# A change to a kernel

A Trainium2 kernel in Tile for eight cores. Each change is traced through the code before it is run; then its result is given, and at the end why.

## The inputs

From the reference program:

~~~python
kernel_name = 'mk_decoder_postln_d1_seqx_r2_5411ae'
~~~

The reference program's inputs, by name, type and shape, before any split over the cores:

~~~text
x: bfloat16 [8, 512, 512]
ctx_768: bfloat16 [8, 512, 384]
L0_attn_ln_gamma: bfloat16 [512]
L0_attn_ln_beta: bfloat16 [512]
L0_attn_w_qkv: bfloat16 [512, 3072]
L0_attn_w_out: bfloat16 [1024, 512]
L0_attn_log_temp: bfloat16 [1]
L0_xattn_Wq: bfloat16 [512, 512]
L0_xattn_bq: bfloat16 [512]
L0_xattn_Wk: bfloat16 [384, 512]
L0_xattn_bk: bfloat16 [512]
L0_xattn_Wv: bfloat16 [384, 512]
L0_xattn_bv: bfloat16 [512]
L0_xattn_Wo: bfloat16 [512, 512]
L0_xattn_bo: bfloat16 [512]
L0_ffn_W_fc: bfloat16 [2048, 512]
L0_ffn_b_fc: bfloat16 [2048]
L0_ffn_A_fc: bfloat16 [16, 512]
L0_ffn_B_fc: bfloat16 [2048, 16]
L0_ffn_W_proj: bfloat16 [512, 2048]
L0_ffn_b_proj: bfloat16 [512]
L0_ffn_A_proj: bfloat16 [16, 2048]
L0_ffn_B_proj: bfloat16 [512, 16]
~~~

## The kernel

This version passes the check below.

~~~python
from concourse import mybir
import concourse.bass as bass
from concourse.masks import make_identity
from concourse.replica_groups import get_cc_xor_peer_info
F32 = mybir.dt.float32
BF = mybir.dt.bfloat16
F16 = mybir.dt.float16
I32 = mybir.dt.int32
A = mybir.AluOpType
AF = mybir.ActivationFunctionType
AX = mybir.AxisListType
RG = [list(range(8))]
NCORE = ("core_a", "core_b", "hbm")
OFF = 1536.0
POTC = float.fromhex("0x1.fffffcp+0") / 127.0
def input_shard_spec():
    return {
        "x": (NCORE, None, None),
        "ctx_768": (NCORE, None, None),
        "L0_ffn_W_fc": (NCORE, None),
        "L0_ffn_B_fc": (NCORE, None),
        "L0_ffn_W_proj": (None, NCORE),
        "L0_ffn_A_proj": (None, NCORE),
    }
def kernel(tc, ins, outs):
    nc = tc.nc
    V, S, G, PE, SP = nc.vector, nc.scalar, nc.gpsimd, nc.tensor, nc.sync
    out = outs[0]
    import contextlib
    with contextlib.ExitStack() as es:
        P = es.enter_context(tc.sbuf_pool(name="const", bufs=1))
        W = es.enter_context(tc.sbuf_pool(name="work", bufs=2))
        psA = es.enter_context(tc.psum_pool(name="psA", bufs=2))
        psB = es.enter_context(tc.psum_pool(name="psB", bufs=4))
        def pa(dt=F32, shape=(128, 2, 512)):
            return psA.tile(list(shape), dt, name="pa", tag="pa")
        def pb(dt=F32, shape=(128, 512)):
            return psB.tile(list(shape), dt, name="pb", tag="pb")
        def const(shape, dt, name):
            return P.tile(shape, dt, name=name)
        idf = const([128, 128], F32, "idf")
        make_identity(nc, idf[:])
        idb = const([128, 128], BF, "idb")
        idh = const([128, 128], F16, "idh")
        G.tensor_copy(idb[:], idf[:])
        G.tensor_copy(idh[:], idf[:])
        ones = const([128, 128], BF, "ones")
        V.memset(ones[:], 1.0)
        c129 = const([128, 1], BF, "c129")
        V.memset(c129[:], 129.0)
        eps = const([128, 1], F32, "eps")
        V.memset(eps[:], 1e-5)
        mhalf = const([128, 4], F32, "mhalf")
        V.memset(mhalf[:], -0.5)
        S.preload_act_table_set("natural_log_exp_and_others")
        xs = const([128, 4, 512], BF, "xs")
        SP.dma_start(out=xs[:], in_=ins["x"][0].rearrange("(t p) d -> p t d", p=128))
        gbr = const([8, 128], BF, "gbr")
        S.dma_start(out=gbr[0:4, :], in_=ins["L0_attn_ln_gamma"].rearrange("(k p) -> k p", p=128))
        S.dma_start(out=gbr[4:8, :], in_=ins["L0_attn_ln_beta"].rearrange("(k p) -> k p", p=128))
        lt = const([128, 1], BF, "lt")
        S.dma_start(out=lt[:], in_=ins["L0_attn_log_temp"][:].partition_broadcast(128))
        AR = es.enter_context(tc.tile_pool(name="arena", bufs=1))
        def at(kb, shape, dt, name):
            return AR.tile(shape, dt, name=name, offset=int(kb * 1024))
        wqkv = at(0, [128, 4, 3072], BF, "wqkv")
        wv_ = ins["L0_attn_w_qkv"].rearrange("(k p) n -> p k n", p=128)
        pid = SP.partition_id()
        wsl = at(116, [128, 4, 384], BF, "wsl")
        SP.dma_start(out=wsl[:], in_=wv_[:, :, bass.ds(pid * 384, 384)])
        for c in range(3):
            SP.dma_start(out=wqkv[:, :, c * 1024:(c + 1) * 1024], in_=wv_[:, :, c * 1024:(c + 1) * 1024])
        raw = [at(24 + 16 * i, [128, 8, 512], F32, f"raw{i}") for i in range(3)]
        wout = at(112, [128, 8, 512], BF, "wout")
        def sc(name, n=1):
            return const([128, n], F32, name)
        def pot(dst, src, mul=None):
            if mul is not None:
                V.tensor_scalar(dst, src, mul, 1e-8, A.mult, A.max)
                V.tensor_scalar(dst, dst, POTC, None, A.mult)
            else:
                V.tensor_scalar(dst, src, 1e-8, POTC, A.max, A.mult)
            V.tensor_scalar(dst.bitcast(I32), dst.bitcast(I32), 0x7F800000, None, A.bitwise_and)
        def warm(p, n, rhs=None):
            for _ in range(n):
                mm = PE.matmul(p, lhsT=idb[:], rhs=xs[:, 0, :] if rhs is None else rhs, start=True, stop=True)
                if rhs is None:
                    tc.keep_in_program_order(mm)
        nbar = [0]
        def xpart(src, k, name):
            dst = sc(name, k)
            p = pa(F32, (128, 8, 128)) if k > 4 else pb(F32, (128, 4, 128))
            for i in range(k):
                PE.matmul(p[:, i, :], lhsT=src[:, i:i + 1].to_broadcast([128, 128]), rhs=idf[:], start=True, stop=True)
            V.tensor_reduce(dst[:], p[:, 0:k, :], AX.X, A.max)
            return dst
        def gmax(src, k, nwarm=0):
            nbar[0] += 1
            nm = f"gm{nbar[0]}"
            mine = xpart(src, k, nm + "m")
            if nwarm:
                warm(pb()[:], nwarm)
            ev = const([128, 8, k], F32, nm + "e")
            with tc.collective(replica_groups=RG, shared_outs=[ev[:]], sems=1) as cc:
                (recv,) = cc.sems
                cc.remote_dma_broadcast_einops(ev[:], mine[:], remote_sem=recv, repeat="R p f -> S p R f")
                cc.wait_inc(recv, 16, acquire=[ev[:]])
            dst = sc(nm, k)
            V.tensor_reduce(dst[:], ev[:].rearrange("p r k -> p k r"), AX.X, A.max)
            return dst
        junk = const([128, 2048], BF, "junk")
        def absmax(dst, src, eng=None):
            V.tensor_reduce(dst, src, AX.XY if len(src.shape) == 3 else AX.X, A.max, apply_absolute_value=True)
        def posmax(dst, src):
            V.tensor_scalar(junk[:, 0:src.free_size()], src, 1.0, 0.0, A.mult, A.max, accum_out=dst)
        def ln_stats(src, tag, tiles, act=False):
            n = len(tiles)
            st = W.tile([128, n, 6], F32, name="st", tag=f"st{n}")
            mv = const([128, n, 2], F32, tag + "mv")
            rs = const([128, n], F32, tag + "rs")
            for i, t in enumerate(tiles):
                V.bn_stats(st[:, i, :], src(t))
                V.bn_aggr(mv[:, i, :], st[:, i, :])
            if act:
                S.activation(rs[:], mv[:, :, 1], AF.Ln, bias=eps[:])
                S.activation(rs[:], rs[:], AF.Exp, scale=-0.5)
            else:
                G.tensor_scalar(rs[:], mv[:, :, 1], 1e-5, None, A.add)
                G.tensor_tensor(rs[:], rs[:], mhalf[:, 0:n], A.pow)
            return rs, mv[:, :, 0]
        pg = pb(BF, (128, 8))
        PE.transpose(pg[:], gbr[:], idb[0:8, 0:8])
        gcol = const([128, 8], F32, "gcol")
        V.tensor_copy(gcol[:], pg[:])
        gm_ = sc("gm_", 2)
        V.tensor_reduce(gm_[:], gcol[:].rearrange("p (a k) -> p a k", a=2), AX.X, A.max, apply_absolute_value=True)
        gmx = xpart(gm_, 2, "gmx")
        gsc = sc("gsc", 2)
        pot(gsc[:], gmx[:])
        V.tensor_scalar(gsc[:], gsc[:], 12582912.0, None, A.mult)
        for i in range(2):
            V.tensor_scalar(gcol[:, 4 * i:4 * i + 4], gcol[:, 4 * i:4 * i + 4], gsc[:, i:i + 1], gsc[:, i:i + 1], A.add, A.subtract)
        xh = at(104, [128, 4, 512], F32, "xh")
        for t in range(4):
            rs, mu = ln_stats(lambda t: xs[:, t, :], f"ln0{t}", [t], act=True)
            last = V.tensor_scalar(xh[:, t, :], xs[:, t, :], mu, rs[:], A.subtract, A.mult)
        loc = sc("loc", 2)
        with tc.issue_after(last.ins):
            absmax(loc[:, 1:2], wsl[:])
        h = at(96, [128, 4, 512], F32, "h")
        hm = sc("hm", 4)
        for k in range(4):
            p = pb()
            for t in range(4):
                PE.transpose(p[:, t * 128:(t + 1) * 128], xh[:, t, k * 128:(k + 1) * 128], idf[:])
            S.activation(h[:, k, :], p[:], AF.Identity, bias=gcol[:, 4 + k:5 + k], scale=gcol[:, k:k + 1])
            absmax(hm[:, k:k + 1], h[:, k, :])
        V.tensor_reduce(loc[:, 0:1], hm[:], AX.X, A.max)
        g0 = gmax(loc, 2, 10)
        s_hw = sc("s_hw", 2)
        pot(s_hw[:], g0[:, 0:2])
        s_h, s_w = s_hw[:, 0:1], s_hw[:, 1:2]
        i_hw = sc("i_hw", 2)
        V.reciprocal(i_hw[:], s_hw[:])
        i_h = i_hw[:, 0:1]
        bigw = sc("bigw")
        V.tensor_scalar(bigw[:], s_w, 12582912.0, None, A.mult)
        wosl = at(119, [128, 512], BF, "wosl")
        G.tensor_copy(wosl[0:1, 0:1], s_h[0:1])
        first = SP.dma_start(out=wosl[:], in_=ins["L0_attn_w_out"][bass.ds(pid * 128, 128), :])
        with tc.issue_after(first.ins):
            wfc = const([128, 2, 512], BF, "wfc")
            SP.dma_start(out=wfc[:], in_=ins["L0_ffn_W_fc"].rearrange("(t p) i -> p t i", p=128))
            wpj = const([128, 4, 256], BF, "wpj")
            SP.dma_start(out=wpj[:], in_=ins["L0_ffn_W_proj"].rearrange("(t p) f -> p t f", p=128))
            ctx = const([128, 4, 384], BF, "ctx")
            SP.dma_start(out=ctx[:], in_=ins["ctx_768"][0].rearrange("(t p) d -> p t d", p=128))
            Wk = const([128, 3, 512], BF, "Wk")
            Wv = const([128, 3, 512], BF, "Wv")
            Wq = const([128, 4, 512], BF, "Wq")
            Wo = const([128, 4, 512], BF, "Wo")
            for t, n in ((Wk, "Wk"), (Wv, "Wv"), (Wq, "Wq"), (Wo, "Wo")):
                SP.dma_start(out=t[:], in_=ins["L0_xattn_" + n].rearrange("(k p) n -> p k n", p=128))
            afc = const([16, 512], BF, "afc")
            SP.dma_start(out=afc[:], in_=ins["L0_ffn_A_fc"][:])
            apj = const([16, 256], BF, "apj")
            SP.dma_start(out=apj[:], in_=ins["L0_ffn_A_proj"][:])
            bfc = const([128, 2, 16], BF, "bfc")
            SP.dma_start(out=bfc[:], in_=ins["L0_ffn_B_fc"].rearrange("(t p) r -> p t r", p=128))
            bpj = const([128, 4, 16], BF, "bpj")
            SP.dma_start(out=bpj[:], in_=ins["L0_ffn_B_proj"].rearrange("(t p) r -> p t r", p=128))
            def colvec(name, nt, tag):
                t = const([128, nt], BF, tag)
                with nc.allow_non_contiguous_dma(reason="small bias vectors"):
                    SP.dma_start(out=t[:], in_=ins[name].rearrange("(t p) -> p t", p=128))
                return t, const([128, nt], F32, tag + "f")
            bqb, bqf = colvec("L0_xattn_bq", 4, "bq")
            bkb, bkf = colvec("L0_xattn_bk", 4, "bk")
            bvb, _ = colvec("L0_xattn_bv", 4, "bv")
            bfcb, bfcf = colvec("L0_ffn_b_fc", 16, "bfcv")
            bob = const([128, 512], BF, "bob")
            bpb = const([128, 512], BF, "bpb")
            SP.dma_start(out=bob[:], in_=ins["L0_xattn_bo"][:].partition_broadcast(128))
            SP.dma_start(out=bpb[:], in_=ins["L0_ffn_b_proj"][:].partition_broadcast(128))
        hT = at(112, [128, 4, 512], BF, "hT")
        for k in range(4):
            t16 = W.tile([128, 512], F16, name="h16", tag="t16")
            V.tensor_scalar(t16[:], h[:, k, :], i_h, OFF - 0.5 + 2.0 ** -9, A.mult, A.add)
            V.tensor_scalar(hT[:, k, :], t16[:], OFF, None, A.subtract)
        def transpose4(src, ident, nk, post):
            for k in range(nk):
                p = pb(BF, (128, 512))
                for t in range(4):
                    PE.transpose(p[:, t * 128:(t + 1) * 128], src[:, t, k * 128:(k + 1) * 128], ident[:])
                post(k, p)
        one = sc("one")
        V.memset(one[:], 1.0)
        nbigw = sc("nbigw")
        V.tensor_scalar(nbigw[:], bigw[:], -1.0, None, A.mult)
        for c in range(6):
            for k in range(4):
                wsl_ = wqkv[:, k, c * 512:(c + 1) * 512]
                if c < 4:
                    V.tensor_scalar(wsl_, wsl_, bigw[:], nbigw[:], A.add, A.add)
                else:
                    jk = junk[:].bitcast(F32)[:, (k % 2) * 512:(k % 2) * 512 + 512]
                    G.tensor_scalar(jk, wsl_, one[:], bigw[:], A.mult, A.add)
                    G.tensor_scalar(wsl_, jk, one[:], nbigw[:], A.mult, A.add)
        rm = sc("rm", 12)
        for i in (0, 1):
            for j in range(0, 8, 2):
                p = pa()
                for u in range(2):
                    c0 = i * 1024 + (j + u) * 128
                    for k in range(4):
                        PE.matmul(p[:, u, :], lhsT=wqkv[:, k, c0:c0 + 128], rhs=hT[:, k, :], start=k == 0, stop=k == 3)
                S.activation(raw[i][:, j:j + 2, :], p[:], AF.Identity)
                absmax(rm[:, i * 4 + j // 2:i * 4 + j // 2 + 1], raw[i][:, j:j + 2, :])
        for t in range(4):
            p = pa()
            for u in range(2):
                c0 = 2048 + u * 512
                for k in range(4):
                    PE.matmul(p[:, u, :], lhsT=hT[:, k, t * 128:(t + 1) * 128], rhs=wqkv[:, k, c0:c0 + 512], start=k == 0, stop=k == 3)
            S.activation(raw[2][:, 2 * t:2 * t + 2, :], p[:], AF.Identity)
            absmax(rm[:, 8 + t:9 + t], raw[2][:, 2 * t:2 * t + 2, :])
        rml = sc("rml", 4)
        absmax(rml[:, 1:2], wosl[:])
        absmax(rml[:, 2:3], wfc[:])
        absmax(rml[:, 3:4], wpj[:])
        V.tensor_reduce(rml[:, 0:1], rm[:], AX.X, A.max)
        g1 = gmax(rml, 4)
        s_q = sc("s_q")
        pot(s_q[:], g1[:, 0:1], s_h)
        i_q = sc("i_q")
        V.reciprocal(i_q[:], s_q[:])
        c1 = sc("c1")
        V.tensor_tensor(c1[:], s_h, i_q[:], A.mult)
        QT = at(72, [128, 8, 512], BF, "QT")
        KT = at(80, [128, 8, 512], BF, "KT")
        VV = at(88, [128, 8, 512], BF, "VV")
        offt = const([128, 1], F32, "offt")
        V.memset(offt[:], OFF - 0.5 + 2.0 ** -11)
        for j in range(8):
            for i, dst in ((0, QT), (1, KT)):
                t16 = W.tile([128, 512], F16, name="t16", tag=f"q16{i}")
                e = V if j == 0 else G
                e.tensor_scalar(t16[:], raw[i][:, j, :], c1[:], offt[:], A.mult, A.add)
                e.tensor_scalar(dst[:, j, :], t16[:], 1.0, -OFF, A.mult, A.add)
        for j in range(0, 8, 2):
            t16 = W.tile([128, 2, 512], F16, name="v16", tag="v16")
            G.tensor_scalar(t16[:], raw[2][:, j:j + 2, :], c1[:], offt[:], A.mult, A.add)
            G.tensor_scalar(VV[:, j:j + 2, :], t16[:], 1.0, -OFF, A.mult, A.add)
        s_wo = sc("s_wo")
        pot(s_wo[:], g1[:, 1:2])
        i_wo = sc("i_wo")
        V.reciprocal(i_wo[:], s_wo[:])
        nbo = sc("nbo")
        V.tensor_scalar(nbo[:], s_wo[:], -OFF, None, A.mult)
        SP.dma_start(out=wout[:], in_=ins["L0_attn_w_out"].rearrange("(k p) n -> p k n", p=128))
        offr = sc("offr")
        V.memset(offr[:], OFF)
        for f, b in ((bqf, bqb), (bkf, bkb), (bfcf, bfcb)):
            G.tensor_copy(f[:], b[:])
        tmp = sc("tmp")
        S.activation(tmp[:], lt[:], AF.Exp)
        tmi = const([128, 1], I32, "tmi")
        V.tensor_scalar(tmi[:], tmp[:], 4096.0, -0.4999, A.mult, A.add)
        V.tensor_copy(tmp[:], tmi[:])
        dsc = sc("dsc")
        V.tensor_tensor(dsc[:], s_q[:], s_q[:], A.mult)
        V.tensor_scalar(dsc[:], dsc[:], tmp[:], 32.0 / 4096.0, A.mult, A.mult)
        Y = [at(16 * g, [128, 4, 4, 512], F16, f"Y{g}") for g in range(4)]
        ym = sc("ym", 16)
        for hp in range(8):
            g, hh = divmod(2 * hp, 4)
            for mt in range(4):
                pt = pa()
                for e in range(2):
                    o = e * 64
                    PE.matmul(pt[:, e, :], lhsT=KT[o:o + 64, hp, mt * 128:(mt + 1) * 128], rhs=QT[o:o + 64, hp, :], start=True, stop=True)
                S.activation(Y[g][:, hh:hh + 2, mt, :], pt[:], AF.Identity, scale=1.0 / 32.0)
            for e in range(2):
                yi = Y[g][:, hh + e, :, :].rearrange("p m n -> p (m n)").bitcast(I32)
                ab = W.tile([128, 1024], I32, name="ab", tag="ab")
                V.tensor_scalar(ab[:], yi, 0x7FFF7FFF, None, A.bitwise_and)
                posmax(ym[:, 2 * hp + e:2 * hp + e + 1], ab[:].bitcast(F16))
        ctxT = at(104, [128, 3, 512], BF, "ctxT")
        transpose4(ctx, idb, 3, lambda k, p: S.activation(ctxT[:, k, :], p[:], AF.Identity))
        KX = const([128, 4, 512], BF, "KX")
        VX = const([128, 4, 512], BF, "VX")
        for j in range(4):
            p = pb()
            for k in range(3):
                PE.matmul(p[:], lhsT=Wk[:, k, j * 128:(j + 1) * 128], rhs=ctxT[:, k, :], start=k == 0, stop=k == 2)
            S.activation(KX[:, j, :], p[:], AF.Identity, bias=bkf[:, j:j + 1])
            p = pb()
            for k in range(3):
                PE.matmul(p[:], lhsT=ctxT[:, k, j * 128:(j + 1) * 128], rhs=Wv[:, k, :], start=k == 0, stop=k == 2)
            S.activation(VX[:, j, :], p[:], AF.Identity)
        bx = const([128, 512], F32, "bx")
        p = pb()
        for k in range(4):
            PE.matmul(p[:], lhsT=bvb[:, k:k + 1].to_broadcast([128, 128]), rhs=Wo[:, k, :], start=k == 0, stop=False)
        PE.matmul(p[:], lhsT=ones[0:1, :], rhs=bob[0:1, :], start=False, stop=True)
        S.activation(bx[:], p[:], AF.Identity)
        yml = sc("yml")
        V.tensor_reduce(yml[:], ym[:], AX.X, A.max)
        g2 = gmax(yml, 1)
        s_d = sc("s_d")
        pot(s_d[:], g2[:], dsc[:])
        i_d = sc("i_d")
        V.reciprocal(i_d[:], s_d[:])
        c3 = sc("c3")
        V.tensor_tensor(c3[:], dsc[:], i_d[:], A.mult)
        eb = sc("eb")
        V.tensor_scalar(eb[:], s_d[:], -(OFF + 127.0), None, A.mult)
        pc = pb(F32, (128, 8))
        for j in range(8):
            for mt in range(4):
                PE.matmul(pc[:, j:j + 1], lhsT=VV[:, 2 * mt + j // 4, (j % 4) * 128:(j % 4) * 128 + 128], rhs=c129[:], start=mt == 0, stop=mt == 3)
        ncor = sc("ncor", 8)
        V.tensor_scalar(ncor[:], pc[:], -1.0, None, A.mult)
        am = sc("am", 16)
        EB = [y[:].bitcast(BF) for y in Y]
        sums = {}
        def expo(i):
            g, hh = divmod(i, 4)
            ps = sums[i] = pb(F32, (128, 4))
            yv = Y[g][:, hh, :, :].rearrange("p m n -> p (m n)")
            ev_ = EB[g][:, hh, :, :]
            (G if i >= 2 else V).tensor_scalar(yv, yv, c3[:], offt[:], A.mult, A.add)
            S.activation(ev_.rearrange("p m n -> p (m n)"), yv, AF.Exp, bias=eb[:], scale=s_d[:])
            for nt in range(4):
                for mt in range(4):
                    PE.matmul(ps[:, nt:nt + 1], lhsT=ev_[:, mt, nt * 128:(nt + 1) * 128], rhs=ones[:, 0:1], start=mt == 0, stop=mt == 3)
        def norm(i):
            g, hh = divmod(i, 4)
            rnb = W.tile([128, 4], BF, name="rnb", tag="rnb")
            with nc.allow_low_precision("softmax reciprocal in bf16"):
                V.reciprocal(rnb[:], sums[i][:])
            p = pb()
            for c in range(4):
                PE.matmul(p[:, c * 128:(c + 1) * 128], lhsT=rnb[:, c:c + 1].to_broadcast([128, 128]), rhs=idb[:], start=True, stop=True)
            rb = W.tile([128, 512], BF, name="rb", tag="rb")
            r = S.activation(rb[:], p[:], AF.Identity)
            ev_ = EB[g][:, hh, :, :]
            (G if i in (9, 11, 13) else V).tensor_tensor(ev_, ev_, rb[:].unsqueeze(1).to_broadcast([128, 4, 512]), A.mult)
            return r
        def amax(i):
            posmax(am[:, i:i + 1], EB[i // 4][:, i % 4, :, :].rearrange("p m n -> p (m n)"))
        for i in range(16):
            expo(i)
            if i:
                norm(i - 1)
            if i > 1:
                amax(i - 2)
        last_r = norm(15)
        amax(14)
        amax(15)
        with tc.issue_after(last_r.ins):
            for k in range(0, 8, 2):
                t16 = W.tile([128, 2, 512], F16, name="w16", tag="v16")
                S.activation(t16[:], wout[:, k:k + 2, :], AF.Identity, bias=offr[:], scale=i_wo[:])
                S.activation(wout[:, k:k + 2, :], t16[:], AF.Identity, bias=nbo[:], scale=s_wo[:])
        aml = sc("aml")
        V.tensor_reduce(aml[:], am[:], AX.X, A.max)
        g3 = gmax(aml, 1)
        s_a = sc("s_a")
        pot(s_a[:], g3[:])
        i_a = sc("i_a")
        V.reciprocal(i_a[:], s_a[:])
        aoff = sc("aoff")
        V.memset(aoff[:], 128.5 + 2.0 ** -10)
        O = at(96, [128, 8, 512], F32, "O")
        om = sc("om", 8)
        for hp in range(8):
            g, hh = divmod(2 * hp, 4)
            for e in range(2):
                ev_ = EB[g][:, hh + e, :, :].rearrange("p m n -> p (m n)")
                k = "VVPAVVPVAVPVVAPV"[2 * hp + e]
                if k == "P":
                    G.tensor_scalar(ev_, ev_, i_a[:], aoff[:], A.mult, A.add)
                elif k == "A":
                    S.activation(ev_, ev_, AF.Identity, bias=aoff[:], scale=i_a[:])
                else:
                    V.tensor_scalar(ev_, ev_, i_a[:], aoff[:], A.mult, A.add)
            p = pb()
            for mt in range(4):
                for e in range(2):
                    hd = (2 * hp + e) * 64
                    PE.matmul(p[e * 64:e * 64 + 64, :], lhsT=VV[:, 2 * mt + hd // 512, hd % 512:hd % 512 + 64], rhs=EB[g][:, hh + e, mt, :], start=mt == 0, stop=mt == 3)
            S.activation(O[:, hp, :], p[:], AF.Identity, bias=ncor[:, hp:hp + 1])
            absmax(om[:, hp:hp + 1], O[:, hp, :])
        oml = sc("oml")
        V.tensor_reduce(oml[:], om[:], AX.X, A.max)
        g4 = gmax(oml, 1, 9)
        s_aq = sc("s_aq")
        V.tensor_tensor(s_aq[:], s_a[:], s_q[:], A.mult)
        s_o = sc("s_o")
        pot(s_o[:], g4[:], s_aq[:])
        i_o = sc("i_o")
        V.reciprocal(i_o[:], s_o[:])
        c5 = sc("c5")
        V.tensor_tensor(c5[:], s_aq[:], i_o[:], A.mult)
        OB = at(64, [128, 8, 512], BF, "OB")
        for j in range(0, 8, 2):
            t16 = W.tile([128, 2, 512], F16, name="o16", tag="v16")
            if j < 4:
                V.tensor_scalar(t16[:], O[:, j:j + 2, :], c5[:], offt[:], A.mult, A.add)
                V.tensor_scalar(OB[:, j:j + 2, :], t16[:], 1.0, -OFF, A.mult, A.add)
            else:
                S.activation(t16[:], O[:, j:j + 2, :], AF.Identity, bias=offt[:], scale=c5[:])
                (V if j < 6 else G).tensor_scalar(OB[:, j:j + 2, :], t16[:], 1.0, -OFF, A.mult, A.add)
        pm = sc("pm", 4)
        pp = [pa(), pa()]
        def oproj(t, k):
            return PE.matmul(pp[t // 2][:, t % 2, :], lhsT=OB[:, k, t * 128:(t + 1) * 128], rhs=wout[:, k, :], start=k == 0, stop=k == 7)
        for k in range(8):
            for t in range(2):
                oproj(t, k)
        for t in range(2, 4):
            for k in range(8):
                last_o = oproj(t, k)
        for t in range(4):
            absmax(pm[:, t:t + 1], pp[t // 2][:, t % 2, :])
        fsc = sc("fsc", 2)
        V.tensor_scalar(fsc[:], g1[:, 2:4], 1.0 / 127.0, None, A.mult)
        fin = sc("fin", 2)
        V.reciprocal(fin[:], fsc[:])
        fin2 = sc("fin2", 2)
        V.tensor_scalar(fin2[:], fin[:], 2.0, None, A.mult)
        fnb = sc("fnb", 2)
        V.tensor_scalar(fnb[:], fsc[:], -OFF, None, A.mult)
        wfc16 = wfc[:].bitcast(F16)
        G.tensor_scalar(wfc16, wfc[:], fin[:, 0:1], offr[:], A.mult, A.add)
        wpj16 = wpj[:].bitcast(F16)
        G.tensor_scalar(wpj16, wpj[:], fin[:, 1:2], offr[:], A.mult, A.add)
        with tc.issue_after(last_o.ins):
            p = pb(BF, (128, 1024))
            for t in range(2):
                PE.transpose(p[0:16, t * 128:(t + 1) * 128], bfc[:, t, :], idb[:])
            for t in range(4):
                PE.transpose(p[0:16, 256 + t * 128:256 + (t + 1) * 128], bpj[:, t, :], idb[:])
            bfcT = const([16, 256], BF, "bfcT")
            bpjT = const([16, 512], BF, "bpjT")
            V.tensor_scalar(bfcT[:], p[0:16, 0:256], fin2[0:16, 0:1], None, A.mult)
            V.tensor_scalar(bpjT[:], p[0:16, 256:768], fin2[0:16, 1:2], None, A.mult)
            wfT = const([128, 4, 256], BF, "wfT")
            wpT = const([128, 2, 512], BF, "wpT")
            for i2 in range(2):
                p = pb(F32, (128, 2, 256))
                for i in range(2):
                    ib = i2 * 2 + i
                    PE.matmul(p[:, i, :], lhsT=afc[:, ib * 128:(ib + 1) * 128], rhs=bfcT[:], start=i == 0, stop=False, skip_group_check=True)
                    for t in range(2):
                        PE.matmul(p[:, i, t * 128:(t + 1) * 128], lhsT=wfc16[:, t, ib * 128:(ib + 1) * 128], rhs=idh[:], start=False, stop=True, skip_group_check=True)
                S.activation(wfT[:, i2 * 2:i2 * 2 + 2, :], p[:], AF.Identity, bias=fnb[:, 0:1], scale=fsc[:, 0:1])
            for fb in range(2):
                p = pb()
                PE.matmul(p[:], lhsT=apj[:, fb * 128:(fb + 1) * 128], rhs=bpjT[:], start=True, stop=False, skip_group_check=True)
                for t in range(4):
                    PE.matmul(p[:, t * 128:(t + 1) * 128], lhsT=wpj16[:, t, fb * 128:(fb + 1) * 128], rhs=idh[:], start=False, stop=True, skip_group_check=True)
                S.activation(wpT[:, fb, :], p[:], AF.Identity, bias=fnb[:, 1:2], scale=fsc[:, 1:2])
        pml = sc("pml")
        V.tensor_reduce(pml[:], pm[:], AX.X, A.max)
        g5 = gmax(pml, 1)
        s_y = sc("s_y")
        pot(s_y[:], g5[:], s_o[:])
        i_y = sc("i_y")
        V.reciprocal(i_y[:], s_y[:])
        c6 = sc("c6")
        V.tensor_tensor(c6[:], s_o[:], i_y[:], A.mult)
        res = const([128, 4, 512], F32, "res")
        x1 = at(96, [128, 4, 512], BF, "x1")
        x1T = at(100, [128, 4, 512], BF, "x1T")
        QX = at(104, [128, 4, 512], BF, "QX")
        OX = at(108, [128, 4, 512], BF, "OX")
        x2 = at(112, [128, 4, 512], BF, "x2")
        x2T = at(116, [128, 4, 512], BF, "x2T")
        WFT = at(32, [128, 8, 1024], BF, "WFT")
        WPT = at(48, [128, 8, 1024], BF, "WPT")
        for dst, src in ((WFT, wfT), (WPT, wpT)):
            with tc.collective(replica_groups=RG, shared_outs=[dst[:]], sems=1) as cc:
                (recv,) = cc.sems
                cc.remote_dma_broadcast_einops(dst[:], src[:].rearrange("p a b -> p (a b)"), remote_sem=recv, repeat="R p f -> S p R f")
                cc.wait_inc(recv, 16, acquire=[dst[:]])
        blocks = [(0, 2), (2, 2)]
        HT = [at(72 + 8 * b, [128, 16, 256], BF, f"HT{b}") for b in range(2)]
        def norm_T(src, bT, t0, n, tag, add):
            for t in range(t0, t0 + n):
                rs, mu = ln_stats(lambda t: res[:, t, :], f"{tag}{t}", [t], act=src is x1)
                V.tensor_scalar(src[:, t, :], res[:, t, :], mu, rs[:], A.subtract, A.mult)
                p = pb(BF, (128, 4, 128))
                for k in range(4):
                    PE.transpose(p[:, k, :], src[:, t, k * 128:(k + 1) * 128], idb[:])
                if src is x1 and t0 == 0:
                    S.activation(bT[:, :, t * 128:(t + 1) * 128], p[:], AF.Identity)
                else:
                    V.tensor_copy(bT[:, :, t * 128:(t + 1) * 128], p[:])
                nb = W.tile([128, 1], F32, name="nb", tag="nb")
                G.tensor_scalar(nb[:], mu, -1.0, rs[:], A.mult, A.mult)
                G.tensor_scalar(res[:, t, :], res[:, t, :], rs[:], nb[:], A.mult, A.add)
                G.tensor_tensor(res[:, t, :], res[:, t, :], add, A.add)
        r16 = junk[:].bitcast(F16).rearrange("p (t d) -> p t d", t=4)
        for t in range(4):
            S.activation(r16[:, t, :], pp[t // 2][:, t % 2, :], AF.Identity, bias=offt[:], scale=c6[:])
        warm(pb()[:], 10, r16[:, 0, :].bitcast(BF))
        for b, (t0, n) in enumerate(blocks):
            c0, cn = t0 * 128, n * 128
            for t in range(t0, t0 + n):
                V.scalar_tensor_tensor(res[:, t, :], r16[:, t, :], s_y[:], xs[:, t, :], A.mult, A.add)
            norm_T(x1, x1T, t0, n, f"ln1{b}", bx[:])
            for j in range(4):
                p = pb()
                for k in range(4):
                    PE.matmul(p[:, 0:cn], lhsT=Wq[:, k, j * 128:(j + 1) * 128], rhs=x1T[:, k, c0:c0 + cn], start=k == 0, stop=k == 3)
                if b == 0 and j % 2:
                    S.activation(QX[:, j, c0:c0 + cn], p[:, 0:cn], AF.Identity, bias=bqf[:, j:j + 1])
                else:
                    V.tensor_scalar(QX[:, j, c0:c0 + cn], p[:, 0:cn], bqf[:, j:j + 1], None, A.add)
        last_exp = None
        EX = {}
        def xexp(b, g):
            nonlocal last_exp
            t0, n = blocks[b]
            c0, cn = t0 * 128, n * 128
            E = EX[b, g] = at(8 * g, [128, 4, 4, cn], BF, f"E{b}{g}")
            for hh in range(0, 4, 2):
                for m2 in range(2):
                    pt = pa(F32, (128, 2, 2, 256))
                    if b == 0:
                        warm(pt[:, 0, :, :].rearrange("p a b -> p (a b)"), 1, r16[:, 0, :].bitcast(BF))
                    for u in range(2):
                        mt = m2 * 2 + u
                        for e in range(2):
                            o = (hh + e) * 32
                            PE.matmul(pt[:, e, u, 0:cn], lhsT=KX[o:o + 32, g, mt * 128:(mt + 1) * 128], rhs=QX[o:o + 32, g, c0:c0 + cn], start=True, stop=True, tile_position=(o, 0))
                    last_exp = S.activation(E[:, hh:hh + 2, 2 * m2:2 * m2 + 2, :].rearrange("p a b c -> p a (b c)"), pt[:, :, :, 0:cn].rearrange("p a b c -> p a (b c)"), AF.Exp, scale=32.0 ** -0.5)
        def xav(b, g):
            t0, n = blocks[b]
            c0, cn = t0 * 128, n * 128
            E = EX[b, g]
            p = pb(F32, (128, 2, 256))
            for w in (1, 0):
                for mt in range(4):
                    for hh in range(4):
                        o = hh * 32
                        lhs = ones[:, 0:32] if w else VX[:, mt, g * 128 + o:g * 128 + o + 32]
                        PE.matmul(p[o:o + 32, w, 0:cn], lhsT=lhs, rhs=E[:, hh, mt, :], start=mt == 0, stop=mt == 3, tile_position=(0, o))
            rx = W.tile([128, 256], F32, name="rx", tag="rb")
            V.reciprocal(rx[:, 0:cn], p[:, 1, 0:cn])
            V.tensor_tensor(OX[:, g, c0:c0 + cn], p[:, 0, 0:cn], rx[:, 0:cn], A.mult)
        every = [at(8 * t, [128, 8, 512], BF, f"every{t}") for t in range(4)]
        ov = out.rearrange("b (t p) d -> t p b d", p=128)
        y = at(96, [128, 4, 512], BF, "y")
        def to_rank0(cc, t):
            recv = cc.sems[t]
            for arm in tc.SwitchCoreId([mybir.EngineType.Pool], n=128):
                r = arm.logical % 8
                to = get_cc_xor_peer_info(arm.logical, r)
                cc.remote_dma(every[t][:, r, :], y[:, t, :], remote_sem=recv, pid=to.peer_pid, routing_id=to.peer_routing_id, dma_engine_mask=to.peer_dma_mask)
                if r == 0:
                    incs = [bin(get_cc_xor_peer_info(arm.logical ^ q, q).peer_dma_mask).count("1") for q in range(8)]
                    cc.wait_inc(recv, sum(incs), acquire=[every[t][:]])
        def pre(b):
            t0, n = blocks[b]
            for t in range(t0, t0 + n):
                p = pb()
                for k in range(4):
                    PE.matmul(p[:], lhsT=OX[:, k, t * 128:(t + 1) * 128], rhs=Wo[:, k, :], start=k == 0, stop=k == 3)
                V.tensor_tensor(res[:, t, :], res[:, t, :], p[:], A.add)
        def pren(b):
            t0, n = blocks[b]
            norm_T(x2, x2T, t0, n, f"ln2{b}", bpb[:])
        def fc(b, f0, f1):
            t0, n = blocks[b]
            c0, cn = t0 * 128, n * 128
            for f in range(f0, f1):
                p = pb()
                for k in range(4):
                    w0 = k * 256 + (f % 2) * 128
                    PE.matmul(p[:, 0:cn], lhsT=WFT[:, f // 2, w0:w0 + 128], rhs=x2T[:, k, c0:c0 + cn], start=k == 0, stop=k == 3)
                if b == 0:
                    V.tensor_scalar(HT[b][:, f, :], p[:, 0:cn], bfcf[:, f:f + 1], None, A.add)
                else:
                    S.activation(HT[b][:, f, :], p[:, 0:cn], AF.Gelu, bias=bfcf[:, f:f + 1])
        def proj(t):
            b, i = divmod(t, 2)
            p = pb()
            for f in range(16):
                PE.matmul(p[:], lhsT=HT[b][:, f, i * 128:(i + 1) * 128], rhs=WPT[:, f // 2, (f % 2) * 512:(f % 2) * 512 + 512], start=f == 0, stop=f == 15)
            return p
        def fin(t, p):
            V.tensor_tensor(res[:, t, :], res[:, t, :], p[:], A.add)
            rs, mu = ln_stats(lambda t: res[:, t, :], f"ln3{t}", [t])
            V.tensor_scalar(y[:, t, :], res[:, t, :], mu, rs[:], A.subtract, A.mult)
        for g in range(4):
            xexp(0, g)
            if g:
                xav(0, g - 1)
        xexp(1, 0)
        xav(0, 3)
        xexp(1, 1)
        pre(0)
        pren(0)
        xav(1, 0)
        fc(0, 0, 4)
        xexp(1, 2)
        xav(1, 1)
        fc(0, 4, 10)
        xexp(1, 3)
        xav(1, 2)
        fc(0, 10, 16)
        xav(1, 3)
        with tc.issue_after(last_exp.ins):
            for f in range(0, 16, 4):
                S.activation(HT[0][:, f:f + 4, :], HT[0][:, f:f + 4, :], AF.Gelu)
            pre(1)
            p0 = proj(0)
            pren(1)
            fin(0, p0)
            fin(1, proj(1))
            fc(1, 0, 16)
        with tc.collective(replica_groups=RG, shared_outs=[e[:] for e in every], sems=4) as cc:
            for t in range(4):
                if t > 1:
                    fin(t, proj(t))
                to_rank0(cc, t)
                SP.dma_start(out=ov[t], in_=every[t][:], cond=pid == 0)
~~~

## The check

Each version is built for the chip and then run in the instruction-level simulator with its race detector on. The run must end, and the outputs must be finite and agree with the reference within bounds. A version can fail by a data race, a semaphore race, a deadlock, NaN or inf, wrong values, a read of memory that it has not written, or a refusal by the build. The simulator fills memory that was never written with NaN and refuses most reads of bytes that still belong to an earlier tile. Tile gives a tile its slot at its first write; tiles of one tag take their slots in the order in which the code first writes them, while other ready work may be reordered; a deadlock over slots is found when the kernel is built.

## Change 1, to the kernel above

~~~diff
--- before.py
+++ after.py
@@ -87,11 +87,12 @@
                 if rhs is None:
                     tc.keep_in_program_order(mm)
         nbar = [0]
+        last_x = [None]
         def xpart(src, k, name):
             dst = sc(name, k)
             p = pa(F32, (128, 8, 128)) if k > 4 else pb(F32, (128, 4, 128))
             for i in range(k):
-                PE.matmul(p[:, i, :], lhsT=src[:, i:i + 1].to_broadcast([128, 128]), rhs=idf[:], start=True, stop=True)
+                last_x[0] = PE.matmul(p[:, i, :], lhsT=src[:, i:i + 1].to_broadcast([128, 128]), rhs=idf[:], start=True, stop=True)
             V.tensor_reduce(dst[:], p[:, 0:k, :], AX.X, A.max)
             return dst
         def gmax(src, k, nwarm=0):
@@ -250,6 +251,18 @@
         absmax(rml[:, 3:4], wpj[:])
         V.tensor_reduce(rml[:, 0:1], rm[:], AX.X, A.max)
         g1 = gmax(rml, 4)
+        for f, b in ((bqf, bqb), (bkf, bkb), (bfcf, bfcb)):
+            G.tensor_copy(f[:], b[:])
+        ctxT = at(104, [128, 3, 512], BF, "ctxT")
+        KX = const([128, 4, 512], BF, "KX")
+        VX = const([128, 4, 512], BF, "VX")
+        with tc.issue_after(last_x[0].ins):
+            transpose4(ctx, idb, 3, lambda k, p: S.activation(ctxT[:, k, :], p[:], AF.Identity))
+            for j in range(4):
+                p = pb()
+                for k in range(3):
+                    PE.matmul(p[:], lhsT=Wk[:, k, j * 128:(j + 1) * 128], rhs=ctxT[:, k, :], start=k == 0, stop=k == 2)
+                S.activation(KX[:, j, :], p[:], AF.Identity, bias=bkf[:, j:j + 1])
         s_q = sc("s_q")
         pot(s_q[:], g1[:, 0:1], s_h)
         i_q = sc("i_q")
@@ -280,8 +293,10 @@
         SP.dma_start(out=wout[:], in_=ins["L0_attn_w_out"].rearrange("(k p) n -> p k n", p=128))
         offr = sc("offr")
         V.memset(offr[:], OFF)
-        for f, b in ((bqf, bqb), (bkf, bkb), (bfcf, bfcb)):
-            G.tensor_copy(f[:], b[:])
+        for k in range(0, 8, 2):
+            t16 = W.tile([128, 2, 512], F16, name="w16", tag="v16")
+            G.tensor_scalar(t16[:], wout[:, k:k + 2, :], i_wo[:], offr[:], A.mult, A.add)
+            G.tensor_scalar(wout[:, k:k + 2, :], t16[:], s_wo[:], nbo[:], A.mult, A.add)
         tmp = sc("tmp")
         S.activation(tmp[:], lt[:], AF.Exp)
         tmi = const([128, 1], I32, "tmi")
@@ -305,28 +320,21 @@
                 ab = W.tile([128, 1024], I32, name="ab", tag="ab")
                 V.tensor_scalar(ab[:], yi, 0x7FFF7FFF, None, A.bitwise_and)
                 posmax(ym[:, 2 * hp + e:2 * hp + e + 1], ab[:].bitcast(F16))
-        ctxT = at(104, [128, 3, 512], BF, "ctxT")
-        transpose4(ctx, idb, 3, lambda k, p: S.activation(ctxT[:, k, :], p[:], AF.Identity))
-        KX = const([128, 4, 512], BF, "KX")
-        VX = const([128, 4, 512], BF, "VX")
-        for j in range(4):
-            p = pb()
-            for k in range(3):
-                PE.matmul(p[:], lhsT=Wk[:, k, j * 128:(j + 1) * 128], rhs=ctxT[:, k, :], start=k == 0, stop=k == 2)
-            S.activation(KX[:, j, :], p[:], AF.Identity, bias=bkf[:, j:j + 1])
-            p = pb()
-            for k in range(3):
-                PE.matmul(p[:], lhsT=ctxT[:, k, j * 128:(j + 1) * 128], rhs=Wv[:, k, :], start=k == 0, stop=k == 2)
-            S.activation(VX[:, j, :], p[:], AF.Identity)
-        bx = const([128, 512], F32, "bx")
-        p = pb()
-        for k in range(4):
-            PE.matmul(p[:], lhsT=bvb[:, k:k + 1].to_broadcast([128, 128]), rhs=Wo[:, k, :], start=k == 0, stop=False)
-        PE.matmul(p[:], lhsT=ones[0:1, :], rhs=bob[0:1, :], start=False, stop=True)
-        S.activation(bx[:], p[:], AF.Identity)
         yml = sc("yml")
         V.tensor_reduce(yml[:], ym[:], AX.X, A.max)
         g2 = gmax(yml, 1)
+        bx = const([128, 512], F32, "bx")
+        with tc.issue_after(last_x[0].ins):
+            for j in range(4):
+                p = pb()
+                for k in range(3):
+                    PE.matmul(p[:], lhsT=ctxT[:, k, j * 128:(j + 1) * 128], rhs=Wv[:, k, :], start=k == 0, stop=k == 2)
+                V.tensor_copy(VX[:, j, :], p[:])
+            p = pb()
+            for k in range(4):
+                PE.matmul(p[:], lhsT=bvb[:, k:k + 1].to_broadcast([128, 128]), rhs=Wo[:, k, :], start=k == 0, stop=False)
+            PE.matmul(p[:], lhsT=ones[0:1, :], rhs=bob[0:1, :], start=False, stop=True)
+            V.tensor_copy(bx[:], p[:])
         s_d = sc("s_d")
         pot(s_d[:], g2[:], dsc[:])
         i_d = sc("i_d")
@@ -365,7 +373,7 @@
             rb = W.tile([128, 512], BF, name="rb", tag="rb")
             r = S.activation(rb[:], p[:], AF.Identity)
             ev_ = EB[g][:, hh, :, :]
-            (G if i in (9, 11, 13) else V).tensor_tensor(ev_, ev_, rb[:].unsqueeze(1).to_broadcast([128, 4, 512]), A.mult)
+            (G if i in (9, 11) else V).tensor_tensor(ev_, ev_, rb[:].unsqueeze(1).to_broadcast([128, 4, 512]), A.mult)
             return r
         def amax(i):
             posmax(am[:, i:i + 1], EB[i // 4][:, i % 4, :, :].rearrange("p m n -> p (m n)"))
@@ -373,16 +381,14 @@
             expo(i)
             if i:
                 norm(i - 1)
-            if i > 1:
+            if i > 1 and i - 2 not in (9, 11):
                 amax(i - 2)
-        last_r = norm(15)
+            if i == 14:
+                amax(9)
+        norm(15)
         amax(14)
+        amax(11)
         amax(15)
-        with tc.issue_after(last_r.ins):
-            for k in range(0, 8, 2):
-                t16 = W.tile([128, 2, 512], F16, name="w16", tag="v16")
-                S.activation(t16[:], wout[:, k:k + 2, :], AF.Identity, bias=offr[:], scale=i_wo[:])
-                S.activation(wout[:, k:k + 2, :], t16[:], AF.Identity, bias=nbo[:], scale=s_wo[:])
         aml = sc("aml")
         V.tensor_reduce(aml[:], am[:], AX.X, A.max)
         g3 = gmax(aml, 1)
~~~

### Trace

1. The diff, hunk by hunk:
   - `last_x = [None]` is added, and `xpart` stores its last matmul in it.
   - After `g1`, the three bias copies on G, `ctxT` (arena 104), the `KX` and `VX` declarations, the `ctx` transposes and the `KX` matmuls are placed. The PE work sits under `tc.issue_after(last_x[0].ins)`. It uses tag `pb` (7 tiles).
   - After the `offr` memset, the bias copies go and four `wout` quantising pairs on G arrive, with tag `v16`.
   - The old ctxT/KX/VX/bx block goes. VX and bx return after `g2`, under a new `issue_after`, with V evacuating `pb`.
   - `norm(13)` moves from G to V.
   - `amax(9)` and `amax(11)` move, and the ACT quantising of `wout` with its `last_r` edge goes.

2. `last_x[0]`. Is it the intended instruction? `xpart` overwrites the list on every trip. For `gmax(rml, 4)`, i = 0..3 leaves the fourth matmul. For `gmax(yml, 1)` the single matmul is left. Earlier calls (`gmx` with k=2, `g0` with k=2) are overwritten before any use. The value is a matmul result with `.ins`, the same kind that `last_o` holds from `oproj`. The list is never `None` when read.

3. Does an `issue_after` edge close a cycle? The edge makes the block's PE instructions follow the `g1` matmul. That matmul needs `rml`, which comes from `rm`, `wosl`, `wfc` and `wpj`; none of them needs ctxT or KX. The `g2` matmul needs `yml`, made from `ym`, which needs Y, which needs QT and KT; none needs VX or bx. No edge returns.

4. PSUM slots of tag `pb`, four banks. Around g1: xpart's tile (1), transposes (3), KX (4). The xpart tile is first written before the block in both code order and edge order. Each transpose tile is drained by one ACT Identity and each KX tile by one ACT Identity, so a tile that finds all four slots held waits only for the drain of an earlier tile. The transpose tile is `pb(BF, (128, 512))`, 1 KiB in a 2 KiB bank, and its output dtype matches `ctx` and `idb`. After g2: xpart (1), VX (4), bx (1), `pc` (1), then `sums[0]`. The V copies depend only on their own matmuls, so nothing waits on a later tile of the tag. KX closes with `start=k == 0, stop=k == 2`, one group per bank.

5. Arena bytes. ctxT is 3*512*2 = 3072 bytes, 104 to 107 KiB. Which tiles overlap? `xh` at 104..112, whose readers are the PE transposes feeding `h`, ahead of `g0`; and `O` at 96..112, first written after `g3`. `h` is 96..104, `hT` and `wout` start at 112, VV ends at 96, raw ends at 72. ctxT now lives from after g1 until the VX matmuls after g2. O's first write follows in the code, so Tile's tracked dependencies order it behind those reads. Nothing between takes 104..107.

6. Bytes before reads. KX uses `bkf`, and its copy `G.tensor_copy(f[:], b[:])` now stands above KX; `bkb` is filled by DMA much earlier. `bqf` and `bfcf` come from the same loop. ctx and Wk were loaded before. VX's matmuls read Wv and ctxT; bx's read `bvb`, `Wo`, `ones` and `bob`, all written long before. VX is first read by `xav`, and bx by `norm_T(x1, ...)`, both far after g2. `transpose4` is defined before g1.

7. The engine changes. `V.tensor_copy(VX[:, j, :], p[:])` reads one PSUM input and writes SBUF in bf16, which is legal for VectorE. The `bx` copy is fp32 to fp32. Values equal the former Identity without bias.

8. `wout` on G. First trip, k=0: `G.tensor_scalar(t16[:], wout[:, 0:2, :], i_wo[:], offr[:], A.mult, A.add)`, then back into `wout[:, 0:2, :]` with `s_wo` and `nbo`. All operands are SBUF, so the Trainium skill's rule that GpSimd cannot touch PSUM is not met. `i_wo`, `s_wo`, `nbo` and `offr` are written in lines above; the DMA into `wout` is above too. Last trip k=6 covers 6:8, so all 8 slabs are covered. Could the rounding differ from ACT's single fused rounding? `pot` masks with 0x7F800000, so s_wo is a power of two and its reciprocal exact; the multiply adds no rounding, and the add then rounds to f16 at spacing 1 around 1536. The second line scales by a power of two and subtracts 1536 times it, exact for integers. The same numbers result.

9. Tag `v16`, two slots: VV's four tiles (G, G), then w16's four (G, G), then o16's four. The order VV, w16, o16 is unchanged. Each w16 tile is read by the very next G line and released. The next reader of `wout` is `oproj`, after the G writes by tracked dependency. No slot cycle.

10. Does the read between cores in G's two instructions matter? Both touch the same partitions per core, and the dependency is carried by Tile.

11. The amax schedule. i=2..15 gives i-2 = 0..13, minus 9 and 11. `i == 14` adds 9, then the tail gives 14, 11 and 15. All sixteen columns of `am` are written before `V.tensor_reduce(aml[:], am[:], ...)`. At i=14, `norm(13)` and `amax(12)` have been traced; `norm(9)` was traced at i=10 and `norm(11)` at i=12, so each amax reads a normalised block. The next write of EB is the quantising after g3.

12. `norm(13)` on V: `ev_` and `rb` are both SBUF bf16 starting at partition 0, so the differing-quadrant hazard does not arise. `rb` has two slots; norms 9 and 11 hold one each while G works, and G's work needs only `rb` and EB, already available. A slot wait by norm 13 on norm 11's reader ends when G finishes. No return path: G's norm(11) does not need expo or amax work behind norm(13).

13. Removing `last_r` removes only a NoSync order on ACT; data dependencies remain tracked. `junk` is used by `posmax` on V alone in this span.

14. Weighing: no race, cycle, unwritten read or changed value was found. The riskiest new access is ctxT held across the score loop; it closes because its 104..107 KiB is taken next only by `O`, written after g3. The forecast is that the version passes.

Verdict before the run: it passes the check (chance of passing: 90 in 100).

### Result

The version passed the check.

## Why change 1 passed

A near version read memory that it had not written, or went out of bounds:

~~~text
concourse.bass_interp.WorkerFailure: Worker process crashed during simulation: 1 (exit code 1), 2 (exit code 1), 3 (exit code 1), 4 (exit code 1), 5 (exit code 1), 6 (exit code 1), 7 (exit code 1), 8 (exit code 1)
Worker 1 raised RuntimeError: Attempt to read data for sbuf tensor bkf_291 (id: 64) accessed memory that's uninitialized
(The other workers' errors are in this exception's `raised`, and on stderr.)
~~~

From that version to this one:

~~~diff
--- before.py
+++ after.py
@@ -252,4 +252,6 @@
         V.tensor_reduce(rml[:, 0:1], rm[:], AX.X, A.max)
         g1 = gmax(rml, 4)
+        for f, b in ((bqf, bqb), (bkf, bkb), (bfcf, bfcb)):
+            G.tensor_copy(f[:], b[:])
         ctxT = at(104, [128, 3, 512], BF, "ctxT")
         KX = const([128, 4, 512], BF, "KX")
@@ -296,6 +298,4 @@
             G.tensor_scalar(t16[:], wout[:, k:k + 2, :], i_wo[:], offr[:], A.mult, A.add)
             G.tensor_scalar(wout[:, k:k + 2, :], t16[:], s_wo[:], nbo[:], A.mult, A.add)
-        for f, b in ((bqf, bqb), (bkf, bkb), (bfcf, bfcb)):
-            G.tensor_copy(f[:], b[:])
         tmp = sc("tmp")
         S.activation(tmp[:], lt[:], AF.Exp)
~~~

The change moves the `KX` work above the `offr` memset, directly after `g1`. That block reads the fp32 bias column in `S.activation(KX[:, j, :], p[:], AF.Identity, bias=bkf[:, j:j + 1])`. `colvec` fills only the bf16 tile (`bkb`) by DMA; the fp32 tile is merely declared, and its only writer is `G.tensor_copy(f[:], b[:])` in the loop over `(bqf, bqb), (bkf, bkb), (bfcf, bfcb)`.

The version keeps that loop above the `KX` block, so the write is traced before the read and Tile orders the ACT read behind the G copy. In the earlier kernel the loop followed the `offr` memset, with the `KX` block later still, so the order held there too.

The near version differs only in leaving the loop after the `wout` lines, below `KX`. Its message names exactly this tile: `bkf_291 ... accessed memory that's uninitialized`. A read traced before any write has no producer to wait for; the later copy can only be ordered after it. The deciding rule is that Tile derives dependencies from accesses in code order, which the Tile description and the code support; the message confirms the consequence. On a chip the same order would use stale bytes as bias (not run).

The trace in hindsight. Step 6 decided it: it found the `bkf` copy standing above `KX`, which is the order the near version lacks. One unsupported step: step 12 says "norms 9 and 11 hold one each while G works", but `norm(10)` and `norm(12)` take slots of the two-slot `rb` as well, and a slot comes from whichever is free, so the code alone does not show that norms 9 and 11 hold both slots at once. Its conclusion, no return path, is borne out by the build. Step 5's list of tiles that overlap `ctxT` is incomplete: it omits `QX` at 104..108 KiB, which is written only after `O`, so its conclusion stands. The pass also settles, for the build and simulator, the doubts over `pb` and `v16` slots and over the `issue_after` edges.

To carry over. When a consumer block is moved earlier in a Tile kernel, check that the writer of every operand it reads, small bias columns and dtype-converted copies included, still stands above it in code order.
